# A change to a kernel

A Trainium2 kernel in raw Bass. Each change is traced through the code before it is run; then its result is given, and at the end why.

## The inputs

From the reference program:

~~~python
kernel_name = 'mk_gnn_resnorm_d4_gnn_r64_809bf7'
~~~

The reference program's inputs, by name, type and shape:

~~~text
x: float32 [100000, 64]
src: int32 [25000]
dst: int32 [25000]
edge_attr_32: float32 [25000, 32]
node_vec: float32 [100000]
L0_gnn_msg_w1: float32 [160, 64]
L0_gnn_msg_b1: float32 [64]
L0_gnn_msg_w2: float32 [64, 64]
L0_gnn_msg_b2: float32 [64]
L0_gnn_upd_w1: float32 [128, 64]
L0_gnn_upd_b1: float32 [64]
L0_gnn_upd_w2: float32 [64, 64]
L0_gnn_upd_b2: float32 [64]
L0_gnn_ln_g: float32 [64]
L0_gnn_ln_b: float32 [64]
L1_gnn_Wq: float32 [64, 64]
L1_gnn_bq: float32 [64]
L1_gnn_Wk: float32 [64, 64]
L1_gnn_bk: float32 [64]
L1_gnn_Wv: float32 [64, 64]
L1_gnn_bv: float32 [64]
L1_gnn_Wo: float32 [64, 64]
L1_gnn_bo: float32 [64]
L1_gnn_Wf: float32 [64, 64]
L1_gnn_bf: float32 [64]
L1_gnn_gamma: float32 [64]
L1_gnn_beta: float32 [64]
L3_gnn_W0: float32 [64, 64]
L3_gnn_b0: float32 [64]
L3_gnn_W1: float32 [64, 64]
L3_gnn_b1: float32 [64]
L3_gnn_W2: float32 [64, 64]
L3_gnn_b2: float32 [64]
~~~

## The kernel

This version passes the check below. Parts that the changes do not touch are left out, as marked.

~~~python
import concourse.bass as bass
from concourse import mybir
from contextlib import ExitStack
import itertools
F32 = mybir.dt.float32
I32 = mybir.dt.int32
ALU = mybir.AluOpType
ACT = mybir.ActivationFunctionType
AX = mybir.AxisListType
N = 100000
E = 25000
H = 64
# ... lines 13 to 15 left out
EPS = 1e-5
P = 128
# ... lines 18 to 26 left out
STEPS = 50
TILES = STEPS * CT
CW = CT * P
ROWS = STEPS * CW
NP = 125
NPP = N // NP
G = NPP // STEPS
DW = G * H
QN = 4
QW = (G // QN) * NP
def steps(eng, peeled=2):
    for it in range(peeled):
        yield it, it % 2, it // 2
    with eng.Fori(0, (STEPS - peeled) // 2) as i:
        yield i * 2 + peeled, 0, i + peeled // 2
        yield i * 2 + (peeled + 1), 1, i + peeled // 2
def wake(eng, sem, value, woke):
    eng.wait_ge(sem, value)
    eng.sem_inc(woke, 1)
class Chain:
    def __init__(self, eng, sem, links=0):
        self.eng, self.sem, self.links, self.step, self.n = eng, sem, links, 0, 0
    def start(self, step):
        assert self.n in (0, self.links), (self.n, self.links)
        self.step, self.n = step, 0
    def __call__(self, ins):
        self.n += 1
        ins.then_inc(self.sem, 1)
        self.eng.wait_ge(self.sem, self.step * self.links + self.n)
SCOPES = itertools.count()
def scope(nc, ctx):
    n = next(SCOPES)
    used = []
    def sem(name):
        used.append(nc.alloc_semaphore(f"{name}_{n}"))
        return used[-1]
# ... lines 63 to 67 left out
    sb = lambda name, shape, dt=F32: ctx.enter_context(nc.sbuf_tensor(f"{name}_{n}", shape, dt))
    ps = lambda name, shape: ctx.enter_context(nc.psum_tensor(f"{name}_{n}", shape, F32))
    return sb, ps, sem
def rows_of(table):
    return table.rearrange("(p n) h -> p (n h)", p=NP)
def halves(table):
    return table.rearrange("n (two h) -> (n two) h", two=2)
def over_tiles(col, width, n):
    return col.unsqueeze(2).to_broadcast([col.shape[0], n, width])
def over_rows(vec, parts, n):
    return vec[0:parts, :].unsqueeze(1).to_broadcast([parts, n, H])
def tiled(ap, n):
    return ap.rearrange("p (n h) -> p n h", n=n)
# ... lines 81 to 84 left out
def load_constants(nc, g):
    with ExitStack() as ctx:
        sb, ps, sem = scope(nc, ctx)
# ... lines 88 to 98 left out
        def _(sp):
            n = [0]
            def load(dst, src):
# ... lines 102 to 127 left out
def sort_edges(nc, g):
    with ExitStack() as ctx:
        sb, ps, sem = scope(nc, ctx)
# ... lines 131 to 151 left out
        s_dve, s_turn, s_turned, s_words = sem("dve_step"), sem("turn_ready"), sem("turned"), sem("words_stored")
        s_zero, s_next, s_same, s_keep = sem("zero_ready"), sem("next_loaded"), sem("same_ready"), sem("keep_stored")
        s_flt, s_cols, s_wr, s_out = sem("floats_ready"), sem("columns_turned"), sem("words_ready"), sem("columns_kept")
        w_pool = sem("pool_woke")
# ... lines 156 to 229 left out
        def _(pe):
            for n in range(2 * (LOGS - LOGW)):
                pe.wait_ge(s_turn, n + 1)
                src = bufs[TURNS[n]]
                for b in range(4):
                    last = pe.transpose(pT[:, b * P:(b + 1) * P], src[:, b * P:(b + 1) * P], ident[:, :])
                last.then_inc(s_turned, 1)
            pe.wait_ge(s_flt, 1)
            for n, (_, q, a) in enumerate(OUTS):
                for b in range(2):
                    last = pe.transpose(pU[n][:, b * P:(b + 1) * P], flt[:, q, a, b * P:(b + 1) * P], ident[:, :])
# ... lines 241 to 318 left out
def gather_pass(nc, g, table, width, index, keep_in, dt, fill=None):
    with ExitStack() as ctx:
        sb, ps, sem = scope(nc, ctx)
# ... lines 322 to 353 left out
def first(it, n):
    return isinstance(it, int) and it < n
def scatter_steps(pool, gather, scatter):
    for it, b, k in steps(pool, 4):
# ... lines 358 to 360 left out
    for it in (STEPS - 2, STEPS - 1):
        scatter(it, it % 2, it // 2)
def load_keep(sp, g, row, parts, keep, loaded, used, dma=None):
    for it, b, k in steps(sp):
# ... lines 365 to 369 left out
def messages(nc, g):
    with ExitStack() as ctx:
        sb, ps, sem = scope(nc, ctx)
# ... lines 373 to 378 left out
        hT = sb("hT", [H, CW])
# ... lines 380 to 382 left out
        rows = sb("sum_rows", [P, 2, CT, H])
# ... lines 384 to 391 left out
        ix_ready, turned, cat, eat, hid, act_h, msg, act_m = (sem(n) for n in (
# ... lines 393 to 395 left out
        w_pool, w_pe, w_dve = sem("pool_woke"), sem("pe_woke"), sem("dve_woke")
# ... lines 397 to 430 left out
        def _(pe):
            for it, b, k in steps(pe):
# ... lines 433 to 436 left out
                for t in range(CT):
                    last = pe.transpose(pE[:, t * P:(t + 1) * P], ea[:, b, t, :].bitcast(F32), g["ident"][:, :])
# ... lines 439 to 448 left out
                for t in range(CT):
                    last = pe.transpose(pB[:, t * H:(t + 1) * H], run[:, b, t * P:(t + 1) * P], g["ident"][0:H, 0:H])
                last.then_inc(back, 1)
        @block.scalar
        def _(act):
            for it, b, k in steps(act):
# ... lines 455 to 458 left out
                act.wait_ge(turned, it + 1)
                if not first(it, 1):
                    act.wait_ge(hid, it)
                act.activation(catT[:, :], pT[b][:, :], ACT.Copy).then_inc(cat, 1)
                act.wait_ge(hid, it + 1)
                if not first(it, 1):
                    act.wait_ge(msg, it)
                act.activation(hT[:, :], pH[:, :], ACT.Relu, bias=g["b_msg1"][:, 0:1]).then_inc(act_h, 1)
# ... lines 467 to 469 left out
                act.activation(mT[:, :], pM[:, :], ACT.Identity, bias=g["b_msg2"][:, 0:1]).then_inc(act_m, 1)
        @block.vector
        def _(dve):
            dve.tensor_scalar(g["src_x"][:, :], g["record"][:, :, ED], 2.0, None, ALU.mult)
            for it, b, k in steps(dve):
                if not first(it, 2):
                    wake(dve, turned, it - 1, w_dve)
                dve.tensor_copy(ea[:, b, :, :], g["record"][:, bass.ds(it * CT, CT), 0:ED]).then_inc(ea_ready, 1)
                wake(dve, got[b], (k + 1) * (16 * 2 * CT), w_dve)
                dve.tensor_copy(g["norm_src"][:, bass.ds(it * CT, CT)], ends[:, b, :, 0, H])
                dve.tensor_copy(g["norm_dst"][:, bass.ds(it * CT, CT)], ends[:, b, :, 1, H]).then_inc(norms, 1)
# ... lines 481 to 490 left out
                dve.tensor_tensor_scan(run[:, b, :], keep[:, b, :], mT[:, :],
                                       0.0 if first(it, 1) else run[:, 1 - b, CW - 1:CW], ALU.mult, ALU.add).then_inc(scanned, 1)
# ... lines 493 to 495 left out
                dve.tensor_copy(rows[:, b, :, :].rearrange("p t h -> p (t h)"), pB[:, :]).then_inc(rows_ready, 1)
def attention(nc, g):
    with ExitStack() as ctx:
        sb, ps, sem = scope(nc, ctx)
# ... lines 500 to 511 left out
        rows = sb("sum_rows", [P, 2, CT, H])
        pT = [ps("pT0", [P, CW]), ps("pT1", [P, CW])]
        pQ, pK, pV = ps("pQ", [H, CW]), ps("pK", [H, CW]), ps("pV", [H, CW])
        pS = ps("pS", [P, CW])
# ... lines 516 to 519 left out
        ix_ready, turned, cat, qkv, q_ready, prod_ready, score, clipped, exped, weighed = (sem(n) for n in (
            "index_staged", "ends_turned", "cat_copied", "qkv_ready", "q_biased", "prod_ready", "score_summed", "score_clipped",
            "exp_ready", "values_weighed"))
        scanned, back, rows_ready, s_dve = (sem(n) for n in ("scanned", "sums_turned_back", "sum_rows_ready", "dve_step"))
        w_pool, w_pe, w_dve = sem("pool_woke"), sem("pe_woke"), sem("dve_woke")
        block = ctx.enter_context(nc.Block())
        @block.gpsimd
        def _(pool):
# ... lines 528 to 531 left out
            def gather(it, b, k):
                if not first(it, 2):
                    wake(pool, turned, it - 1, w_pool)
                pool.tensor_copy(ix[:, 0, b, :], g["src_x"][:, bass.ds(it * CT, CT)]).then_inc(ix_ready, 1)
                pool.tensor_copy(ix[:, 1, b, :], g["dst_x"][:, bass.ds(it * CT, CT)]).then_inc(ix_ready, 1)
# ... lines 537 to 539 left out
            def scatter(it, b, k):
                if not first(it, 2):
                    wake(pool, sent[b], k * (16 * CT), w_pool)
                pool.tensor_copy(ix[:, 2, b, :], g["scat_dst_agg"][:, bass.ds(it * CT, CT)]).then_inc(ix_ready, 1)
# ... lines 544 to 547 left out
            for b in range(2):
                pool.wait_ge(sent[b], 16 * CT * STEPS // 2)
        @block.sync
        def _(sp):
            load_keep(sp, g, 0, P, keep, loaded, scanned)
            for b in range(2):
                sp.wait_ge(loaded[b], 16 * STEPS // 2)
        @block.tensor
        def _(pe):
            for it, b, k in steps(pe):
                wake(pe, got[b], (k + 1) * (16 * 2 * CT), w_pe)
                for t in range(CT):
                    last = pe.transpose(pT[b][:, t * P:(t + 1) * P], ends[:, b, t, :, :].rearrange("p e h -> p (e h)"), g["ident"][:, :])
                last.then_inc(turned, 1)
# ... lines 562 to 568 left out
                pe.matmul(pS[:, :], g["head_sum"][:, :], prod[:, :], start=True, stop=True).then_inc(score, 1)
# ... lines 570 to 572 left out
                for t in range(CT):
                    last = pe.transpose(pB[:, t * P:(t + 1) * P], run[:, b, t * P:(t + 1) * P], g["ident"][:, :])
                last.then_inc(back, 1)
        @block.scalar
        def _(act):
            for it, b, k in steps(act):
                act.wait_ge(turned, it + 1)
                if not first(it, 1):
                    act.wait_ge(qkv, it * 3)
                act.activation(catT[:, :], pT[b][:, :], ACT.Copy).then_inc(cat, 1)
# ... lines 583 to 585 left out
                act.activation(qT[:, :], pQ[:, :], ACT.Identity, bias=g["b_q"][:, 0:1]).then_inc(q_ready, 1)
# ... lines 587 to 592 left out
        def _(dve):
            link = Chain(dve, s_dve, 2)
            for it, b, k in steps(dve):
# ... lines 596 to 600 left out
                dve.scalar_tensor_tensor(prod[:, :], pK[:, :], g["b_k"][:, 0:1], qT[:, :], ALU.add, ALU.mult).then_inc(prod_ready, 1)
# ... lines 602 to 604 left out
                dve.tensor_scalar(clip[:, :], pS[:, :], 5.0, -5.0, ALU.min, ALU.max).then_inc(clipped, 1)
                wake(dve, exped, it + 1, w_dve)
                wake(dve, qkv, it * 3 + 3, w_dve)
                dve.scalar_tensor_tensor(mz[0:H, :], pV[:, :], g["b_v"][:, 0:1], e_low[:, :], ALU.add, ALU.mult).then_inc(weighed, 1)
# ... lines 609 to 614 left out
                dve.tensor_tensor_scan(run[:, b, :], keep[:, b, :], mz[:, :],
                                       0.0 if first(it, 1) else run[:, 1 - b, CW - 1:CW], ALU.mult, ALU.add).then_inc(scanned, 1)
# ... lines 617 to 622 left out
                dve.tensor_tensor(rows[:, b, :, :], sums[:, :, 0:H], rz[:, :, :], ALU.mult).then_inc(rows_ready, 1)
def spread(nc, g, table, index, keep_row, weight=None, bias=None, relu=False, scatter_to=None, scatter_ix=None, rows_to=None):
    with ExitStack() as ctx:
        sb, ps, sem = scope(nc, ctx)
# ... lines 627 to 635 left out
        rows = sb("sum_rows", [P, 2, CT, H])
# ... lines 637 to 642 left out
        ix_ready, turned, copied, prod, scaled_up = (sem(n) for n in ("index_staged", "rows_turned", "turned_copied", "product_ready", "rows_scaled"))
        scanned, back, rows_ready, s_dve = (sem(n) for n in ("scanned", "sums_turned_back", "sum_rows_ready", "dve_step"))
        w_pool, w_pe, w_dve = sem("pool_woke"), sem("pe_woke"), sem("dve_woke")
# ... lines 646 to 649 left out
        def _(pool):
            both = 2 if scatter_to is not None else 1
            def gather(it, b, k):
                if not first(it, 2):
                    wake(pool, scaled_up if weight is not None else turned, it - 1, w_pool)
                pool.tensor_copy(ix[:, 0, b, :], index[:, bass.ds(it * CT, CT)]).then_inc(ix_ready, 1)
                wake(pool, ix_ready, it * 2 - 1 if both == 2 and not first(it, 2) else it + 1, w_pool)
                gather_rows(pool, lambda t: got_rows[:, b, t, :], table, ix[:, 0], b, got[b])
            def scatter(it, b, k):
                if not first(it, 2):
                    wake(pool, sent[b], k * (16 * CT), w_pool)
                pool.tensor_copy(ix[:, 1, b, :], scatter_ix[:, bass.ds(it * CT, CT)]).then_inc(ix_ready, 1)
# ... lines 662 to 664 left out
            if scatter_to is not None:
                scatter_steps(pool, gather, scatter)
                for b in range(2):
                    pool.wait_ge(sent[b], per_row * STEPS // 2)
# ... lines 669 to 672 left out
        def _(sp):
            load_keep(sp, g, keep_row, H, keep, loaded, scanned)
            for b in range(2):
                sp.wait_ge(loaded[b], 16 * STEPS // 2)
        @block.tensor
        def _(pe):
            src = scaled if weight is not None else got_rows
            for it, b, k in steps(pe):
# ... lines 681 to 686 left out
                for t in range(CT):
                    last = pe.transpose(pT[b][:, t * P:(t + 1) * P], src[:, b, t, :], g["ident"][:, :])
                last.then_inc(turned, 1)
# ... lines 690 to 695 left out
                for t in range(CT):
                    last = pe.transpose(pB[:, t * H:(t + 1) * H], run[:, b, t * P:(t + 1) * P], g["ident"][0:H, 0:H])
                last.then_inc(back, 1)
        @block.scalar
        def _(act):
            if rows_to is not None:
                act.activation(lone[:, :], bias[0:1, :], ACT.Relu).then_inc(lone_ready, 1)
# ... lines 703 to 705 left out
            for it, b, k in steps(act):
                if weight is not None:
                    act.wait_ge(turned, it + 1)
# ... lines 709 to 711 left out
                if rows_to is not None:
                    act.wait_ge(rows_ready, it + 1)
                    act.dma_start(rows_to[bass.ds(it * CW, CW), :].rearrange("(p t) h -> p t h", t=CT),
                                  rows[:, b, :, :]).then_inc(sent[b], 16)
            if rows_to is not None:
                for b in range(2):
                    act.wait_ge(sent[b], per_row * STEPS // 2)
        @block.vector
        def _(dve):
            def scale(it, b, k):
                wake(dve, got[b], (k + 1) * (16 * CT), w_dve)
                if not first(it, 2):
                    wake(dve, turned, it - 1, w_dve)
                norm = g["norm_src"][:, bass.ds(it * CT, CT)]
                dve.tensor_tensor(scaled[:, b, :, :], got_rows[:, b, :, :], over_tiles(norm, H, CT), ALU.mult).then_inc(scaled_up, 1)
            link = Chain(dve, s_dve, 0 if weight is None else 2 if relu else 1)
            for it, b, k in steps(dve):
# ... lines 729 to 732 left out
                else:
                    wake(dve, turned, it + 1, w_dve)
# ... lines 735 to 739 left out
                dve.tensor_tensor_scan(run[:, b, :], keep[:, b, :], (pM if weight is not None else pT[b])[:, :],
                                       0.0 if first(it, 1) else run[:, 1 - b, CW - 1:CW], ALU.mult, ALU.add).then_inc(scanned, 1)
                wake(dve, back, it + 1, w_dve)
                sums = tiled(pB[:, :], CT)
                if weight is not None:
                    norm = g["norm_dst"][:, bass.ds(it * CT, CT)]
                    link(dve.tensor_tensor(normed[:, :, :], sums, over_tiles(norm, H, CT), ALU.mult))
                    if relu:
                        link(dve.tensor_tensor(biased[:, :, :], normed[:, :, :], over_rows(bias, P, CT), ALU.add))
                if not first(it, 2):
                    wake(dve, sent[b], k * per_row, w_dve)
                if weight is None:
                    dve.tensor_copy(rows[:, b, :, :], sums).then_inc(rows_ready, 1)
                elif relu:
                    dve.tensor_scalar(rows[:, b, :, :], biased[:, :, :], 0.0, None, ALU.max).then_inc(rows_ready, 1)
                else:
                    dve.tensor_tensor(rows[:, b, :, :], normed[:, :, :], over_rows(bias, P, CT), ALU.add).then_inc(rows_ready, 1)
def scatter_rows_of_nodes(nc, g):
    with ExitStack() as ctx:
        sb, ps, sem = scope(nc, ctx)
        ix = sb("ix", [P, 2, CT], I32)
        val = sb("val", [P, 2, CT], I32)
        staged, woke = sem("staged"), sem("pool_woke")
        sent = [sem("rows_sent_even"), sem("rows_sent_odd")]
        block = ctx.enter_context(nc.Block())
        @block.gpsimd
        def _(pool):
            for it, b, k in steps(pool):
                if not first(it, 2):
                    wake(pool, sent[b], k * (16 * CT), woke)
                pool.tensor_copy(val[:, b, :], g["slot_row"][:, bass.ds(it * CT, CT)])
                pool.tensor_copy(ix[:, b, :], g["scat_dst"][:, bass.ds(it * CT, CT)]).then_inc(staged, 1)
                wake(pool, staged, it + 1, woke)
                scatter_rows(pool, g["edge_row"], lambda t: val[:, b, t:t + 1], ix, b, sent[b])
            for b in range(2):
                pool.wait_ge(sent[b], 16 * CT * STEPS // 2)
def dense(nc, g, kind, x, agg, out):
    mlp, attend = kind == "mlp", kind == "attend"
    update = mlp or attend
    with ExitStack() as ctx:
# ... lines 780 to 849 stand in the diff
                    last.then_inc(turned, 1)
                def hidden(it, q):
                    wake(pe, cat, it * QN + (q + 1), w_pe)
# ... lines 853 to 876 stand in the diff
                    if mlp:
                        hidden(it, 0)
                        turn(it, b, 2)
                        hidden(it, 1)
                        project(it, b, 0)
                        turn(it, b, 3)
                        hidden(it, 2)
                        project(it, b, 1)
                        hidden(it, 3)
                    else:
                        project(it, b, 0)
                        turn(it, b, 2)
                        project(it, b, 1)
                        turn(it, b, 3)
                    project(it, b, 2)
                    project(it, b, 3)
        @block.scalar
        def _(act):
            def copy(it, q):
                act.wait_ge(turned, it * QN + (q + 1))
                if not (first(it, 1) and q < 2):
                    act.wait_ge(hid if mlp else outp, it * QN + (q - 1))
                act.activation(cT[q % 2][:, :], pT[q % 2][:, 0:QW], ACT.Copy).then_inc(cat, 1)
            def rectify(it, q):
                act.wait_ge(hid, it * QN + (q + 1))
# ... lines 902 to 916 stand in the diff
                        rectify(it, 0)
# ... lines 918 to 1074 stand in the diff
        sb, ps, sem = scope(nc, ctx)
        for name, shape in (("ident", [P, P]), ("w_msg1", [2 * H, H]), ("w_msg1e", [ED, H]), ("w_msg2", [H, H]),
                            ("w_upd1", [2 * H, H]), ("w_upd2", [H + 1, H]), ("w_out", [2 * H, H]), ("w_conv0", [H, H]),
                            ("w_conv1", [H, H]), ("w_conv2", [H, H]), ("wq", [P, H]), ("wk", [P, H]), ("wv", [P, H]),
                            ("head_sum", [H, P]), ("norm_src", [P, TILES]), ("norm_dst", [P, TILES])):
            g[name] = sb(name, shape)
        for name in ("b_msg1", "b_msg2", "b_upd1", "b_q", "b_k", "b_v"):
            g[name] = sb(name, [H, 1])
        for name in ("r_g", "r_b", "r_gamma", "r_beta", "r_bf", "r_bo", "r_c0", "r_c1", "r_c2"):
            g[name] = sb(name, [P, H])
        for name in ("edge_id", "scat_dst", "dst_id", "edge_id2", "scat_src", "slot_row", "scat_dst_agg", "dst_x", "src_x"):
            g[name] = sb(name, [P, TILES], I32)
        g["record"] = sb("record_of_slot", [P, TILES, ED + 1], I32)
        g["src_row"] = sb("src_row", [P, TILES, 1], I32)
        g["dst_id2"] = sb("dst_id2", [P, TILES, 1], I32)
        dram = lambda name, shape, dt=F32: nc.dram_tensor(name, shape, dt, kind="Internal").ap()
        g["words"] = dram("sort_words", (2, SLOTS + 8), I32)
        g["keep"] = dram("keep", (2, SLOTS + 8))
        g["records"] = dram("records", (E, ED + 1), I32)
        g["edge_row"] = dram("edge_row", (N, 1), I32)
        for name in ("A2", "A3", "X2", "X3"):
            g[name] = dram(name, (N, H))
        for name in ("XA0", "XA1"):
            g[name] = dram(name, (N, 2 * H))
        for name in ("H1", "H2"):
            g[name] = dram(name, (ROWS + 1, H))
        load_constants(nc, g)
        sort_edges(nc, g)
        gather_pass(nc, g, g["records"], ED + 1, g["edge_id"], g["record"], I32, fill=(("A2", None), ("A3", "r_c2")))
        messages(nc, g)
        dense(nc, g, "mlp", g["XA0"], None, g["XA1"])
        attention(nc, g)
        dense(nc, g, "attend", g["XA1"], None, g["X2"])
        gather_pass(nc, g, inputs["dst"], 1, g["edge_id2"], g["dst_id2"], I32)
        spread(nc, g, g["X2"], g["dst_id2"][:, :, 0], 1, scatter_to=g["A2"], scatter_ix=g["scat_src"])
        dense(nc, g, "add", g["X2"], g["A2"], g["X3"])
        scatter_rows_of_nodes(nc, g)
        gather_pass(nc, g, g["edge_row"], 1, g["record"][:, :, ED], g["src_row"], I32)
# ... lines 1113 to 1115 left out
        dense(nc, g, "add", g["X3"], g["A3"], out)
def kernel(**inputs):
    import numpy as np
    import concourse.bacc as bacc
    from concourse.bass_utils import run_bass_kernel_spmd as run
# ... lines 1121 to 1125 left out
    head_sum = (head[:, None] == head[None, :]) / float(np.sqrt(H))
    arrays = {n: np.asarray(a) for n, a in inputs.items()}
    for n in ("src", "dst"):
# ... lines 1129 to 1138 left out
~~~

## The check

Each version is built for the chip and then run in the instruction-level simulator with its race detector on. The run must end, and the outputs must be finite and agree with the reference within bounds. A version can fail by a data race, a semaphore race, a deadlock, NaN or inf, wrong values, a read of memory that it has not written, or a refusal by the build. The simulator fills memory that was never written with NaN and refuses most reads of bytes that still belong to an earlier tile. The race detector takes semaphore waits and drains, with what follows from them, as order. Queue order serves between TensorE's matmuls and transposes, except in the row-tile case below; on another engine it does not order a compute instruction's write after an earlier compute instruction's read, whatever the distance. It also counts as data races, when nothing orders them, two engines on one PSUM bank and 32-partition quadrant, reads included; two matmuls from different row tiles of one tiling mode into one bank and quadrant; and two Pool instructions in which different Q7 cores both read or both write the same 16 partitions, the cores being counted from each operand's start partition. A wait on an engine's compute instruction covers its earlier compute instructions. Most reads of SBUF or PSUM bytes last written under another tensor's name are refused, padding included.

## Change 1, to the kernel above

~~~diff
--- before.py
+++ after.py
@@ -780,70 +780,75 @@
         sb, ps, sem = scope(nc, ctx)
         xa = sb("xa", [NP, 2, G, 2 * H] if update else [NP, 2, 2, DW])
         z = sb("z", [NP, 2, DW])
-        sq = sb("sq", [NP, DW])
+        zsq = sb("zsq", [NP, DW])
         yw = 2 * H if mlp else H
         y = sb("y", [NP, 2, G, yw])
-        SUM, SQUARES, MEAN, VAR, RSTD = range(5)
-        st = sb("stats", [NP, 5, 2, G])
-        minus_half, s_half = sb("minus_half", [NP, 2, G]), sem("exponent_ready")
+        SUM, SQUARES, MEANSQ, VAR, NEGHALF, ROOT, SHIFTED, TMP, THREE_HALVES = range(9)
+        st = sb("stats", [NP, 9, 2, G])
+        which = slice(0, 2) if update else slice(1, 2)
+        MEAN, RSTD = 0, 1
+        pst = ps("pst", [NP, 2, 2, 128])
         load = [sem("loaded_even"), sem("loaded_odd")]
         store = [sem("stored_even"), sem("stored_odd")]
-        z_ready, zsq, y_ready, s_a, s_b, s_p, var_ready, rstd_ready = (sem(n) for n in (
-            "z_ready", "z_squared", "y_ready", "dve_step_h", "dve_step_z", "pool_step", "variance_ready", "rstd_ready"))
-        w_pe, w_pool, w_dve = sem("pe_woke"), sem("pool_woke"), sem("dve_woke")
+        z_ready, z_squared, z_used, y_ready, s_set, s_dve, s_pool, var_ready, root_ready = (sem(n) for n in (
+            "z_ready", "z_squared", "z_used", "y_ready", "constants_ready", "dve_step", "pool_step", "variance_ready", "root_ready"))
+        w_pe, w_pool, w_dve, w_sp = sem("pe_woke"), sem("pool_woke"), sem("dve_woke"), sem("sp_woke")
         if update:
-            h = sb("h", [NP, 2, DW])
             hsq = sb("hsq", [NP, DW])
             d = sb("d", [NP, 2, DW])
-            xb = sb("xb", [NP, DW])
+            xb = sb("xb", [NP, 2, DW])
             u = sb("u", [NP, DW])
-            xh = sb("xh", [NP, DW])
-            rb = sb("rb", [P, H])
             cT = [sb(f"cT{q}", [P, QW]) for q in range(2)]
             pT = [ps(f"pT{q}", [P, 512]) for q in range(2)]
-            turned, cat, outp, h_ready, hsqd, d_ready, xb_ready, s_rb = (sem(n) for n in (
-                "turned", "turned_copied", "rows_out", "h_ready", "h_squared", "d_ready", "biased_x_ready", "bias_ready"))
+            turned, cat, outp, hsqd, d_ready, xb_ready = (sem(n) for n in (
+                "turned", "turned_copied", "rows_out", "h_squared", "d_ready", "biased_x_ready"))
             if mlp:
+                h = sb("h", [NP, 2, DW])
                 hT = [sb(f"hT{q}", [H + 1, QW]) for q in range(2)]
                 pH = [ps(f"pH{q}", [H, 512]) for q in range(2)]
-                pO = [ps("pO", [NP, DW])]
-                pS = ps("pS", [NP, DW])
-                hid, act_h, silu, ones = sem("hidden_summed"), sem("hidden_ready"), sem("silu_ready"), sem("ones_ready")
+                pO = ps("pO", [NP, DW])
+                pS = ps("pS", [NP, DW // 2])
+                hid, act_h, silu, h_ready = sem("hidden_summed"), sem("hidden_ready"), sem("silu_ready"), sem("h_half_ready")
             else:
+                xh = sb("xh", [NP, 2, DW])
                 pO = [ps(f"pO{q}", [NP, DW]) for q in range(2)]
+                wc = sb("w_centred", [2 * H, H])
+                w_mean = sb("w_mean", [2 * H, 1])
+                bias = sb("bias_centred", [1, 8, H])
+                bias_mean = sb("bias_mean", [1, 1])
+                one = sb("one", [1, NP])
+                rstd = sb("rstd_h", [NP, G])
+                xh_ready = sem("xh_ready")
         block = ctx.enter_context(nc.Block())
         gq = G // QN
         LOADS = 16 if update else 32
+        def phases(eng):
+            yield from steps(eng, 4)
+            for it in (STEPS, STEPS + 1):
+                yield it, it % 2, it // 2
+        def tail(it):
+            return isinstance(it, int) and it >= STEPS
         @block.sync
         def _(sp):
-            def put(it, b, k):
-                sp.wait_ge(y_ready, it + 1)
-                sp.dma_start(rows_of(out)[:, bass.ds(it * (G * yw), G * yw)], y[:, b, :, :].rearrange("p n h -> p (n h)")).then_inc(store[b], 16)
             for it, b, k in steps(sp):
                 if not first(it, 2):
                     if update:
-                        sp.wait_ge(h_ready, it - 1)
-                        sp.wait_ge(xb_ready, it - 1)
+                        wake(sp, turned, (it - 1) * QN, w_sp)
+                        wake(sp, xb_ready, it - 1, w_sp)
+                        if mlp:
+                            wake(sp, h_ready, (it - 1) * 2, w_sp)
                     else:
-                        sp.wait_ge(z_ready, it - 1)
+                        wake(sp, z_ready, it - 1, w_sp)
                 if update:
                     sp.dma_start(xa[:, b, :, :].rearrange("p n h -> p (n h)"), rows_of(x)[:, bass.ds(it * (2 * DW), 2 * DW)]).then_inc(load[b], 16)
                 else:
                     sp.dma_start(xa[:, b, 0, :], rows_of(x)[:, bass.ds(it * DW, DW)]).then_inc(load[b], 16)
                     sp.dma_start(xa[:, b, 1, :], rows_of(agg)[:, bass.ds(it * DW, DW)]).then_inc(load[b], 16)
-                if not first(it, 2):
-                    put(it - 2, b, k - 1)
-            for it in (STEPS - 2, STEPS - 1):
-                put(it, it % 2, it // 2)
-            for b in range(2):
-                sp.wait_ge(store[b], 16 * STEPS // 2)
         if update:
             @block.tensor
             def _(pe):
                 def turn(it, b, q):
-                    if q < 2 and not first(it, 1):
-                        wake(pe, cat, it * QN + (q - 1), w_pe)
-                    elif q >= 2:
+                    if not (first(it, 1) and q < 2):
                         wake(pe, cat, it * QN + (q - 1), w_pe)
                     for j in range(gq):
                         last = pe.transpose(pT[q % 2][:, j * NP:(j + 1) * NP], xa[:, b, q * gq + j, :], g["ident"][0:NP, 0:NP])
@@ -853,24 +858,28 @@
                     if not (first(it, 1) and q < 2):
                         wake(pe, act_h, it * QN + (q - 1), w_pe)
                     pe.matmul(pH[q % 2][:, 0:QW], g["w_upd1"][:, :], cT[q % 2][:, :], start=True, stop=True).then_inc(hid, 1)
+                def biases(it, b):
+                    if not first(it, 2):
+                        wake(pe, xh_ready, it - 1, w_pe)
+                    for half in range(2):
+                        pe.matmul(pO[b][:, half * 512:(half + 1) * 512], one[:, :], bias[:, :, :].rearrange("p n h -> p (n h)"), start=True, stop=False)
                 def project(it, b, q):
                     if mlp:
                         wake(pe, act_h, it * QN + (q + 1), w_pe)
-                        if q == 0 and not first(it, 1):
-                            wake(pe, silu, it, w_pe)
-                        left, right, o = hT[q % 2], g["w_upd2"], pO[0]
+                        if q % 2 == 0 and not first(it, 1):
+                            wake(pe, silu, it * 2 + (q // 2 - 1), w_pe)
+                        left, right, o = hT[q % 2], g["w_upd2"], pO
                     else:
                         wake(pe, cat, it * QN + (q + 1), w_pe)
-                        if q == 0 and not first(it, 2):
-                            wake(pe, h_ready, it - 1, w_pe)
-                        left, right, o = cT[q % 2], g["w_out"], pO[b]
+                        left, right, o = cT[q % 2], wc, pO[b]
                     for j in range(gq):
                         c = (q * gq + j) * H
-                        last = pe.matmul(o[:, c:c + H], left[:, j * NP:(j + 1) * NP], right[:, :], start=True, stop=True)
+                        last = pe.matmul(o[:, c:c + H], left[:, j * NP:(j + 1) * NP], right[:, :], start=mlp, stop=mlp or (q * gq + j) % 8 == 7)
                     last.then_inc(outp, 1)
-                if mlp:
-                    pe.wait_ge(ones, 1)
+                pe.wait_ge(s_set, 1)
                 for it, b, k in steps(pe):
+                    if attend:
+                        biases(it, b)
                     wake(pe, load[b], (k + 1) * LOADS, w_pe)
                     turn(it, b, 0)
                     turn(it, b, 1)
@@ -902,15 +911,18 @@
                 if not (first(it, 1) and q < 2):
                     act.wait_ge(outp, it * QN + (q - 1))
                 act.activation(hT[q % 2][0:H, :], pH[q % 2][:, 0:QW], ACT.Relu, bias=g["b_upd1"][:, 0:1]).then_inc(act_h, 1)
-            def square_z(it, b):
-                act.wait_ge(z_ready, it + 1)
-                if not (update or first(it, 1)):
-                    act.wait_ge(var_ready, it)
-                elif update and not first(it, 1):
-                    act.wait_ge(var_ready, it + 1)
-                act.activation(sq[:, :], z[:, b, :], ACT.Square).then_inc(zsq, 1)
-            for it, b, k in steps(act):
-                if update:
+            def weigh(it, half):
+                act.wait_ge(outp, it * QN + (2 * half + 2))
+                if not (first(it, 1) and half == 0):
+                    act.wait_ge(h_ready, it * 2 + half)
+                act.activation(pS[:, :], pO[:, half * 512:(half + 1) * 512], ACT.Silu).then_inc(silu, 1)
+            def put(it, b):
+                act.wait_ge(y_ready, it + 1)
+                act.dma_start(rows_of(out)[:, bass.ds(it * (G * yw), G * yw)], y[:, b, :, :].rearrange("p n h -> p (n h)")).then_inc(store[b], 16)
+            if mlp:
+                act.wait_ge(s_set, 1)
+            for it, b, k in phases(act):
+                if update and not tail(it):
                     copy(it, 0)
                     copy(it, 1)
                     if mlp:
@@ -918,157 +930,166 @@
                         copy(it, 2)
                         rectify(it, 1)
                         copy(it, 3)
+                        weigh(it, 0)
                         rectify(it, 2)
                         rectify(it, 3)
-                        act.wait_ge(outp, it * QN + QN)
-                        if not first(it, 1):
-                            act.wait_ge(h_ready, it)
-                        act.activation(pS[:, :], pO[0][:, :], ACT.Silu).then_inc(silu, 1)
+                        weigh(it, 1)
                     else:
                         copy(it, 2)
                         copy(it, 3)
-                    if not first(it, 1):
-                        square_z(it - 1, 1 - b)
-                    act.wait_ge(h_ready, it + 1)
-                    if not first(it, 1):
-                        act.wait_ge(var_ready, it)
-                    act.activation(hsq[:, :], h[:, b, :], ACT.Square).then_inc(hsqd, 1)
-                else:
-                    square_z(it, b)
-            if update:
-                square_z(STEPS - 1, 1)
+                if not first(it, 1):
+                    act.wait_ge(var_ready, it)
+                if not first(it, 2):
+                    act.wait_ge(z_ready, it - 1)
+                    act.activation(zsq[:, :], z[:, b, :], ACT.Square).then_inc(z_squared, 1)
+                if update and not tail(it):
+                    if mlp:
+                        act.wait_ge(h_ready, it * 2 + 2)
+                    else:
+                        act.wait_ge(outp, it * QN + QN)
+                    act.activation(hsq[:, :], h[:, b, :] if mlp else pO[b][:, :], ACT.Square).then_inc(hsqd, 1)
+                if not mlp:
+                    act.wait_ge(var_ready, it + 1)
+                    act.activation(st[:, ROOT, which, :], st[:, VAR, which, :], ACT.Sqrt).then_inc(root_ready, 1)
+                if not first(it, 3):
+                    put(it - 3, 1 - b)
+            put(STEPS - 1, 1)
+            for b in range(2):
+                act.wait_ge(store[b], 16 * STEPS // 2)
         @block.gpsimd
         def _(pool):
-            link = Chain(pool, s_p, 2 if attend else 1)
-            pool.memset(minus_half[:, :, :], -0.5).then_inc(s_half, 1)
-            pool.wait_ge(s_half, 1)
-            def inverse_root(it, which):
+            link = Chain(pool, s_pool, 12 if mlp else 1 if attend else 0)
+            tail_link = Chain(pool, sem("pool_tail_step"))
+            def inverse_root(it, link):
                 wake(pool, var_ready, it + 1, w_pool)
-                pool.tensor_tensor(st[:, RSTD, which, :], st[:, VAR, which, :], minus_half[:, which, :], ALU.pow).then_inc(rstd_ready, 1)
-            for it, b, k in steps(pool):
-                if update:
-                    X = xa[:, b, :, 0:H]
-                else:
-                    X, A = tiled(xa[:, b, 0, :], G), tiled(xa[:, b, 1, :], G)
-                Z = tiled(z[:, b, :], G)
-                wake(pool, load[b], (k + 1) * LOADS, w_pool)
-                if not update:
-                    if not first(it, 2):
-                        wake(pool, y_ready, it - 1, w_pool)
-                    pool.tensor_tensor(Z, X, A, ALU.add).then_inc(z_ready, 1)
-                    if not first(it, 1):
-                        inverse_root(it - 1, slice(1 - b, 2 - b))
+                r, t = st[:, ROOT, :, :], st[:, TMP, :, :]
+                for n in range(3):
+                    link(pool.tensor_tensor(t, r, r, ALU.mult))
+                    link(pool.tensor_tensor(t, t, st[:, NEGHALF, :, :], ALU.mult))
+                    link(pool.tensor_tensor(t, t, st[:, THREE_HALVES, :, :], ALU.add))
+                    last = pool.tensor_tensor(r, r, t, ALU.mult)
+                    if n < 2:
+                        link(last)
+                last.then_inc(root_ready, 1)
+            for it, b, k in phases(pool):
+                if tail(it):
+                    if mlp:
+                        inverse_root(it, tail_link)
                     continue
                 link.start(it)
+                if not update:
+                    wake(pool, load[b], (k + 1) * LOADS, w_pool)
+                    if not first(it, 2):
+                        wake(pool, z_used, it - 1, w_pool)
+                    pool.tensor_tensor(z[:, b, :], xa[:, b, 0, :], xa[:, b, 1, :], ALU.add).then_inc(z_ready, 1)
+                    continue
+                if mlp:
+                    inverse_root(it, link)
+                wake(pool, load[b], (k + 1) * LOADS, w_pool)
+                if not first(it, 2):
+                    wake(pool, z_ready if mlp else xh_ready, it - 1, w_pool)
+                pool.tensor_tensor(tiled(xb[:, b, :], G), xa[:, b, :, 0:H],
+                                   over_rows(g["r_b" if mlp else "r_beta"], NP, G), ALU.add).then_inc(xb_ready, 1)
+                wake(pool, d_ready, it + 1, w_pool)
                 if not first(it, 1):
                     wake(pool, z_ready, it, w_pool)
-                pool.tensor_tensor(tiled(xb[:, :], G), X, over_rows(g["r_b" if mlp else "r_beta"], NP, G), ALU.add).then_inc(xb_ready, 1)
-                left = xb
-                if attend:
-                    wake(pool, h_ready, it + 1, w_pool)
+                link(pool.tensor_tensor(tiled(u[:, :], G), tiled(d[:, b, :], G),
+                                        over_rows(g["r_g" if mlp else "r_gamma"], NP, G), ALU.mult))
+                if mlp:
                     wake(pool, xb_ready, it + 1, w_pool)
-                    link(pool.tensor_tensor(xh[:, :], xb[:, :], h[:, b, :], ALU.add))
-                    left = xh
-                inverse_root(it, slice(0, 2))
-                wake(pool, d_ready, it + 1, w_pool)
-                if attend:
-                    link(pool.tensor_tensor(tiled(u[:, :], G), tiled(d[:, b, :], G), over_rows(g["r_gamma"], NP, G), ALU.mult))
                 else:
-                    link(pool.tensor_tensor(tiled(u[:, :], G), tiled(d[:, b, :], G), over_rows(g["r_g"], NP, G), ALU.mult))
-                    wake(pool, xb_ready, it + 1, w_pool)
-                if not first(it, 2):
-                    wake(pool, y_ready, it - 1, w_pool)
-                pool.tensor_tensor(z[:, b, :], u[:, :], left[:, :], ALU.add).then_inc(z_ready, 1)
-            if update:
-                inverse_root(STEPS, slice(0, 2))
-            else:
-                inverse_root(STEPS - 1, slice(1, 2))
+                    wake(pool, xh_ready, it + 1, w_pool)
+                if not first(it, 2):
+                    wake(pool, z_used, it - 1, w_pool)
+                pool.tensor_tensor(z[:, b, :], u[:, :], (xb if mlp else xh)[:, b, :], ALU.add).then_inc(z_ready, 1)
         @block.vector
         def _(dve):
-            la, lb = Chain(dve, s_a, 5), Chain(dve, s_b, 2)
             if mlp:
                 dve.memset(y[:, :, :, H:2 * H], 0.0)
-                for q in range(2):
-                    last = dve.memset(hT[q][H:H + 1, :], 1.0)
-                last.then_inc(ones, 1)
-            if update:
-                dve.memset(st[:, :, :, :], 0.0).then_inc(s_rb, 1)
-                dve.wait_ge(s_rb, 1)
+                dve.memset(hT[0][H:H + 1, :], 1.0)
+                dve.memset(hT[1][H:H + 1, :], 1.0)
+            setup = Chain(dve, sem("setup_step"))
+            setup(dve.memset(st[:, :, :, :], 0.0))
+            setup(dve.memset(st[:, THREE_HALVES, :, :], 1.5))
             if attend:
-                dve.tensor_tensor(rb[:, :], g["r_bf"][:, :], g["r_bo"][:, :], ALU.add).then_inc(s_rb, 1)
-                dve.wait_ge(s_rb, 2)
-            def row_sum(link, kind, which, rows):
-                link(dve.tensor_reduce(st[:, kind, which, :], rows, AX.X, ALU.add))
-            def variance(link, which):
-                mean, var = st[:, MEAN, which, :], st[:, VAR, which, :]
-                link(dve.tensor_scalar(mean, st[:, SUM, which, :], 1.0 / H, None, ALU.mult))
-                link(dve.tensor_tensor(var, mean, mean, ALU.mult))
-                link(dve.scalar_tensor_tensor(var, st[:, SQUARES, which, :], 1.0 / H, var, ALU.mult, ALU.subtract))
-                dve.tensor_scalar(var, var, 0.0, EPS, ALU.max, ALU.add).then_inc(var_ready, 1)
-            def normalise(which, src, dst, done):
-                for j in range(G):
-                    last = dve.tensor_scalar(dst[:, j, 0:H], src[:, j * H:(j + 1) * H],
-                                             st[:, MEAN, which, j:j + 1], st[:, RSTD, which, j:j + 1], ALU.subtract, ALU.mult)
-                last.then_inc(done, 1)
-            def h_sum(it, b, k):
+                rb = bias[:, 0, :]
+                setup(dve.tensor_reduce(w_mean[:, :], g["w_out"][:, :], AX.X, ALU.add))
+                setup(dve.tensor_scalar(w_mean[:, :], w_mean[:, :], 1.0 / H, None, ALU.mult))
+                setup(dve.tensor_scalar(wc[:, :], g["w_out"][:, :], w_mean[:, 0:1], None, ALU.subtract))
+                setup(dve.tensor_tensor(rb, g["r_bf"][0:1, :], g["r_bo"][0:1, :], ALU.add))
+                setup(dve.tensor_reduce(bias_mean[:, :], rb, AX.X, ALU.add))
+                setup(dve.tensor_scalar(bias_mean[:, :], bias_mean[:, :], 1.0 / H, None, ALU.mult))
+                setup(dve.tensor_scalar(rb, rb, bias_mean[:, 0:1], None, ALU.subtract))
+                setup(dve.tensor_copy(bias[:, 1:8, :], bias[:, 0:1, :].to_broadcast([1, 7, H])))
+                setup(dve.memset(one[:, :], 1.0))
+            dve.sem_inc(s_set, 1)
+            link = Chain(dve, s_dve, 6 if mlp else 4)
+            def row_stat(kind, which, rows):
+                return dve.tensor_reduce(st[:, kind, which, :], tiled(rows, G), AX.X, ALU.add)
+            def by(kind, which):
+                return over_tiles(pst[:, kind, which, 0:G], H, G)
+            def variance():
+                s, m, v = st[:, SUM, which, :], st[:, MEANSQ, which, :], st[:, VAR, which, :]
+                dve.tensor_scalar(pst[:, MEAN, which, 0:G], s, 1.0 / H, None, ALU.mult)
+                link(dve.scalar_tensor_tensor(m, s, -1.0 / (H * H), s, ALU.mult, ALU.mult))
+                link(dve.scalar_tensor_tensor(v, st[:, SQUARES, which, :], 1.0 / H, m, ALU.mult, ALU.add))
                 if mlp:
-                    wake(dve, silu, it + 1, w_dve)
+                    link(dve.tensor_scalar(v, v, 0.0, EPS, ALU.max, ALU.add))
+                    dve.tensor_scalar(st[:, NEGHALF, which, :], v, -0.5, None, ALU.mult)
+                    shifted = st[:, SHIFTED, which, :].bitcast(I32)
+                    link(dve.tensor_scalar(shifted, v.bitcast(I32), 1, None, ALU.logical_shift_right))
+                    dve.tensor_scalar(st[:, ROOT, which, :].bitcast(I32), shifted, -1.0, float(0x5F3759DF), ALU.mult, ALU.add).then_inc(var_ready, 1)
+                else:
+                    dve.tensor_scalar(v, v, 0.0, EPS, ALU.max, ALU.add).then_inc(var_ready, 1)
+            for it, b, k in phases(dve):
+                link.start(it)
+                h_too = update and not tail(it)
+                z_too = not first(it, 2)
+                if h_too and mlp:
                     wake(dve, load[b], (k + 1) * LOADS, w_dve)
-                    dve.tensor_tensor(tiled(h[:, b, :], G), tiled(pS[:, :], G), xa[:, b, :, 0:H], ALU.add).then_inc(h_ready, 1)
+                    for half in range(2):
+                        n = slice(half * (G // 2), (half + 1) * (G // 2))
+                        wake(dve, silu, it * 2 + (half + 1), w_dve)
+                        dve.tensor_tensor(tiled(h[:, b, :], G)[:, n, :], tiled(pS[:, :], G // 2), xa[:, b, n, 0:H], ALU.add).then_inc(h_ready, 1)
+                if z_too:
+                    wake(dve, z_ready, it - 1, w_dve)
+                    last = row_stat(SUM, 1, z[:, b, :])
+                if h_too and mlp:
+                    wake(dve, h_ready, it * 2 + 2, w_dve)
+                    last = row_stat(SUM, 0, h[:, b, :])
+                if z_too:
+                    wake(dve, z_squared, it - 1, w_dve)
+                    last = row_stat(SQUARES, 1, zsq[:, :])
+                if h_too:
+                    wake(dve, hsqd, it + 1, w_dve)
+                    last = row_stat(SQUARES, 0, hsq[:, :])
+                if not h_too and not z_too:
+                    last = dve.memset(st[:, SUM, 1, :], 0.0)
+                link(last)
+                variance()
+                if z_too:
+                    if not first(it, 4):
+                        wake(dve, store[b], (k - 1) * 16, w_dve)
+                    dve.tensor_tensor(y[:, b, :, 0:H], tiled(z[:, b, :], G), by(MEAN, 1), ALU.subtract).then_inc(z_used, 1)
+                if h_too and not first(it, 2):
+                    wake(dve, z_ready, it - 1, w_dve)
+                if h_too and mlp:
+                    dve.tensor_tensor(tiled(d[:, b, :], G), tiled(h[:, b, :], G), by(MEAN, 0), ALU.subtract)
+                wake(dve, root_ready, it + 1, w_dve)
+                if mlp:
+                    link(dve.tensor_copy(pst[:, RSTD, which, 0:G], st[:, ROOT, which, :]))
+                    if h_too:
+                        dve.tensor_tensor(tiled(d[:, b, :], G), tiled(d[:, b, :], G), by(RSTD, 0), ALU.mult).then_inc(d_ready, 1)
                 else:
-                    wake(dve, outp, it * QN + QN, w_dve)
-                    if not first(it, 2):
-                        wake(dve, z_ready, it - 1, w_dve)
-                    dve.tensor_tensor(tiled(h[:, b, :], G), tiled(pO[b][:, :], G), over_rows(rb, NP, G), ALU.add).then_inc(h_ready, 1)
-                wake(dve, h_ready, it + 1, w_dve)
-                row_sum(la, SUM, 0, tiled(h[:, b, :], G))
-            def z_sum(it, b, which):
-                wake(dve, z_ready, it + 1, w_dve)
-                row_sum(lb, SUM, which, tiled(z[:, b, :], G))
-            def z_squares(it, link, which):
-                wake(dve, zsq, it + 1, w_dve)
-                row_sum(link, SQUARES, which, tiled(sq[:, :], G))
-            def z_norm(it, b, k, which):
-                if not first(it, 2):
-                    wake(dve, store[b], k * 16, w_dve)
-                normalise(which, z[:, b, :], y[:, b, :, :], y_ready)
-            if update:
-                for it, b, k in steps(dve):
-                    la.start(it)
-                    h_sum(it, b, k)
-                    if not first(it, 1):
-                        lb.start(it - 1)
-                        z_sum(it - 1, 1 - b, 1)
-                    wake(dve, hsqd, it + 1, w_dve)
-                    row_sum(la, SQUARES, 0, tiled(hsq[:, :], G))
-                    if not first(it, 1):
-                        z_squares(it - 1, lb, 1)
-                    variance(la, slice(0, 2))
-                    if not first(it, 2):
-                        wake(dve, z_ready, it - 1, w_dve)
-                    wake(dve, rstd_ready, it + 1, w_dve)
-                    normalise(0, h[:, b, :], tiled(d[:, b, :], G), d_ready)
-                    if not first(it, 1):
-                        z_norm(it - 1, 1 - b, k - 1 if b == 0 else k, 1)
-                la.start(STEPS)
-                lb.start(STEPS - 1)
-                z_sum(STEPS - 1, 1, 1)
-                z_squares(STEPS - 1, lb, 1)
-                variance(la, slice(0, 2))
-                wake(dve, rstd_ready, STEPS + 1, w_dve)
-                z_norm(STEPS - 1, 1, STEPS // 2 - 1, 1)
-            else:
-                for it, b, k in steps(dve):
-                    la.start(it)
-                    wake(dve, z_ready, it + 1, w_dve)
-                    row_sum(la, SUM, b, tiled(z[:, b, :], G))
-                    if not first(it, 1):
-                        wake(dve, rstd_ready, it, w_dve)
-                        z_norm(it - 1, 1 - b, k - 1 if b == 0 else k, 1 - b)
-                    z_squares(it, la, b)
-                    variance(la, slice(b, b + 1))
-                wake(dve, rstd_ready, STEPS, w_dve)
-                z_norm(STEPS - 1, 1, STEPS // 2 - 1, 1)
+                    if h_too:
+                        dve.reciprocal(rstd[:, :], st[:, ROOT, 0, :])
+                    link(dve.reciprocal(pst[:, RSTD, 1, 0:G], st[:, ROOT, 1, :]))
+                    if h_too:
+                        dve.tensor_tensor(tiled(d[:, b, :], G), tiled(pO[b][:, :], G), over_tiles(rstd[:, :], H, G), ALU.mult).then_inc(d_ready, 1)
+                        wake(dve, xb_ready, it + 1, w_dve)
+                        dve.tensor_tensor(xh[:, b, :], pO[b][:, :], xb[:, b, :], ALU.add).then_inc(xh_ready, 1)
+                if z_too:
+                    dve.tensor_tensor(y[:, b, :, 0:H], y[:, b, :, 0:H], by(RSTD, 1), ALU.mult).then_inc(y_ready, 1)
 def program(nc, inputs, out):
     g = {"in": inputs}
     with ExitStack() as ctx:
~~~

### Trace

1. Hunks in order.
   - Allocation: `sq` becomes `zsq`, `st` grows to 9 rows, and a PSUM tile `pst` [125,2,2,128] appears. `xb` and `xh` are doubled and `pS` is halved. The attend kind gains `wc`, `w_mean`, `bias`, `bias_mean`, `one` and `rstd`.
   - Sync: the stores leave it, and the load waits change.
   - Tensor: `biases`, accumulating `project`, half-wise `silu` waits, `s_set`.
   - Scalar: `weigh` in halves, squares of z two steps late, Sqrt, and the stores.
   - Pool: Newton iterations (mlp), a z add, a doubled `xb`.
   - Vector: setup chain, `variance`, and a normalise with broadcast `pst`.

2. Sizes. G is 800/50 = 16, DW 1024, QW 500. PSUM banks for mlp: pst 1, pT 2, pH 2, pO 2, pS 1, which makes 8. Attend: 1+2+4 = 7. `pst` is exactly 512 fp32, one bank. SBUF for mlp gains `xb` 4 KB and loses `xh` 4 KB; `st` grows by about half a KB. No space fault shows.

3. Trip counts. `steps(eng, 4)` peels 0 to 3, then Fori runs 23 times giving 4..49, and `phases` adds 50 and 51. `first(it,4)` and `first(it,3)` therefore only meet integers in the peel. Chain counts:
   - Vector mlp links: last, m, v, v, shifted, RSTD copy = 6.
   - Vector otherwise: last, m, v, reciprocal = 4.
   - Pool mlp: 3×3+2 = 11, plus `u` = 12. Attend 1, add 0.
   - `tail_link` never starts, so its values run 1..22.

   All match the constructors.

4. Does attend still compute the same function? `wc` is w_out less its row mean and `bias` is centred, so pO holds h − mean(h). SUM row 0 stays at its memset 0, so VAR row 0 is mean((h − mean(h))²), which is right. But `xh = pO + xb` lacks mean(h), where the old code added full h. That is a constant per row, and z is then normalised over the same 64 columns, so the shift drops out of y. Values agree.

5. The inverse root in mlp. `shifted` is the bits of v shifted by 1; then −1·shifted + 0x5F3759DF in fp32. The Trainium skill's Vector page says integer operands are exact only below 2^24, so the seed is off by some tens of low bits, which is harmless to a seed. Three steps of r·(1.5 − 0.5·v·r²) bring it to fp32 precision. v is at least EPS through `ALU.max, ALU.add`, and row 1 before any z gives exactly EPS. `st` is zeroed first, so there is no unwritten read.

6. Accumulation in pO. `biases` issues `start=True` on columns 0..511 and 512..1023 of pO[b], two banks, M = 125. It clears and sets all bits there. Each later `start=False` matmul adds into its 64 columns; `stop` falls at j index 7 and 15, the last in each bank. No second start enters those banks before the group ends. The skill's PSUM page makes this sound: bits are per quadrant × fp32 column, the bias matmuls write every column of both banks, and both forms write the same 125 partitions.
   Could K=1 against K=128 count as different row tiles? Both start at row 0, and the sizes put them in different tiling modes, while the check's conflict names one mode. Whether queue order holds between sizes is not stated outright; this remains a small doubt.

7. Is pO[b] free for `biases(it)`? It waits xh_ready ≥ it−1, that is, Vector's add for it−2. That add follows `d`, which follows hsqd, so Scalar's Square is covered. At it = 2 the wait is 1; at it = 49 it is 48. In one step Scalar reads pO[b] and Vector reads it after hsqd ≥ it+1, so no bank clash.

8. mlp halves. project q=0 waits silu ≥ 2it−1, which is half 0 of it−1; q=2 waits 2it. weigh(it,0) waits outp ≥ 4it+2 and reads bank 0 while q=2,3 write bank 1. pS reuse waits h_ready ≥ 2it+half. Can Scalar stick at weigh 0? Tensor needs project 1, which needs cat 4it+3, act_h 4it+2 and, for `turn` 3, cat 4it+2; copies 0–3 and rectify 0–1 precede weigh 0. Progress holds.

9. Who guards `pst`? Only Vector touches it.
   - MEAN is rewritten in `variance`, after link(last) of that step; last step's readers lie before the earlier RSTD link.
   - RSTD is rewritten after link 1 of the step, which covers last step's multiplies.
   - Each instruction has at most one PSUM tensor input: z, h, d or y with `by`, pS with `xa`, pO with `rstd` or `xb`. This avoids the page's warning about two.

10. z, zsq, d, y, u.
   - z[b] at it waits z_used ≥ it−1, Vector's subtract in step it, issued before its root wait; z_squared was awaited before it, covering Scalar.
   - zsq and hsq wait var_ready ≥ it, after Vector's reductions.
   - d waits z_ready ≥ it−1, covering Pool's read. The in-place multiply sits after a link, and y's too.
   - y[b] waits store ≥ 16(k−1): at it = 4, 16, store 0. `put(it−3, 1−b)` ends with 48 at 51 and then 49; the final wait is 400.
   - u waits z_ready ≥ it; xb[b] waits z_ready or xh_ready ≥ it−1; xh[b] is behind Vector's z_ready wait.

11. ROOT, VAR, TMP. In mlp Vector writes ROOT and NEGHALF after last step's root_ready wait; Pool reads after var_ready. The unlinked last Pool multiply is covered because the next var_ready follows root_ready. Elsewhere Scalar's Sqrt of step it waits var_ready ≥ it+1, behind both reciprocals of it−1 through their link.

12. Setup. `dve.sem_inc(s_set, 1)` is a sequencer increment, which the PSUM page warns is no completion signal. Here every setup instruction before it has been awaited: the y and hT memsets lie before a linked memset, and `one` is itself linked. So Tensor's read of `one`, `bias`, `wc` and the ones row is ordered.

13. Loads and deadlock. xa[b] reuse waits turned 4(it−1), xb_ready it−1 and h_ready 2(it−1), the only readers. Per step in attend: Scalar squares, Vector makes VAR, Scalar Sqrt, Vector d, Pool z. put(it−3) needs y of Vector step it−1, already reachable. In tails all of root_ready, var_ready and z_squared reach 52, 52 and 50. No cycle appears.

14. Weighing: no certain fault was met. The riskiest new access is the K=1 bias matmul opening the accumulation in pO[b], closed against readers by `wake(pe, xh_ready, it - 1, w_pe)`. The residual doubt is its smaller row tile. A pass is expected.

Verdict before the run: it passes the check (chance of passing: 79 in 100).

### Result

The version passed the check.

## Why change 1 passed

A near version deadlocked:

~~~text
DeadlockException: Deadlock detected!
simulate(): machine quiescent with 16 timeline(s) still parked — deadlock:
  core 0 I-2508: parked on SemWait { wait: SyncWait { sync_type: semaphore, id: 107, ant_name: Some("y_ready_5"), wait_mode: sem_ge_imm, wait_value: Some(50), wait_reg: None }, receive_overhead_ns: 4 }
  core 0 I-2851: parked on SemWait { wait: SyncWait { sync_type: semaphore, id: 110, ant_name: Some("pool_step_5"), wait_mode: sem_ge_imm, wait_value: Some(613), wait_reg: None }, receive_overhead_ns: 35 }
[cut]
~~~

From that version to this one:

~~~diff
--- before.py
+++ after.py
@@ -875,5 +875,5 @@
                     for j in range(gq):
                         c = (q * gq + j) * H
-                        last = pe.matmul(o[:, c:c + H], left[:, j * NP:(j + 1) * NP], right[:, :], start=mlp, stop=True)
+                        last = pe.matmul(o[:, c:c + H], left[:, j * NP:(j + 1) * NP], right[:, :], start=mlp, stop=mlp or (q * gq + j) % 8 == 7)
                     last.then_inc(outp, 1)
                 pe.wait_ge(s_set, 1)
@@ -960,5 +960,6 @@
         def _(pool):
             link = Chain(pool, s_pool, 12 if mlp else 1 if attend else 0)
-            def inverse_root(it):
+            tail_link = Chain(pool, sem("pool_tail_step"))
+            def inverse_root(it, link):
                 wake(pool, var_ready, it + 1, w_pool)
                 r, t = st[:, ROOT, :, :], st[:, TMP, :, :]
@@ -974,7 +975,5 @@
                 if tail(it):
                     if mlp:
-                        link.start(it)
-                        inverse_root(it)
-                        link.n = link.links
+                        inverse_root(it, tail_link)
                     continue
                 link.start(it)
@@ -986,5 +985,5 @@
                     continue
                 if mlp:
-                    inverse_root(it)
+                    inverse_root(it, link)
                 wake(pool, load[b], (k + 1) * LOADS, w_pool)
                 if not first(it, 2):
~~~

The easiest place to break is Pool's two extra trips, it = 50 and 51 in the mlp kind. A full trip makes 12 linked increments: 11 in `inverse_root` and one for `u`. A tail trip makes 11. `Chain` waits for `self.step * self.links + self.n`, so it assumes every earlier step delivered all 12.

In the near version trips 0 to 49 bring `pool_step_5` to 600 and trip 50 brings it to 611. There `link.n = link.links` satisfies the assert in `start` but increments nothing. Trip 51 raises it to 612 and waits for 51 × 12 + 1 = 613, the value in the message. `root_ready` never reaches 52, so Vector never finishes the last y. The wait on `y_ready_5` for 50 is that of `put(STEPS - 1, 1)`.

The passing version gives the tails `tail_link = Chain(pool, sem("pool_tail_step"))`. It has 0 links and is never started, so it waits for 1 to 22, exactly its own increments. The rule comes from the `Chain` code and the message confirms it. The message names the mlp instance, so no failure of the `stop=` lines is shown; attend with the old `stop=True` was not run to an end.

The trace in hindsight. The forecast was right. Step 3 decided it: 11 + 1 = 12 links per full trip, and 2 × 11 = 22 on the separate tail chain.

One slip in step 3: `first(it,4)` and `first(it,3)` "only meet integers in the peel". `phases` also yields the integers 50 and 51; `it < n` is then false, so nothing changes.

Step 14 named the bias matmul as riskiest, while the near version failed at the tail chain that step 3 had closed. Step 6's doubt about the K=1 row tile is settled only for the checker, which raised no conflict; nothing here settles it for a chip.

To carry over. When drain trips are added to a loop whose waits are computed as step × links + n, count the increments of a drain trip; if it makes fewer than a full trip, the next step's wait cannot be met on that semaphore.
